# A change to a kernel

A Trainium2 kernel in Tile for eight cores. Each change is traced through the code before it is run; then its result is given, and at the end why.

## The inputs

From the reference program:

~~~python
kernel_name = 'mk_decoder_postln_d1_seqx_r8_94738b'
~~~

The reference program's inputs, by name, type and shape, before any split over the cores:

~~~text
x: bfloat16 [8, 256, 128]
ctx_1024: bfloat16 [8, 512, 128]
L0_attn_Wq: bfloat16 [128, 128]
L0_attn_bq: bfloat16 [128]
L0_attn_Wk: bfloat16 [128, 128]
L0_attn_bk: bfloat16 [128]
L0_attn_Wv: bfloat16 [128, 128]
L0_attn_bv: bfloat16 [128]
L0_attn_Wo: bfloat16 [128, 128]
L0_attn_bo: bfloat16 [128]
L0_xattn_Wq: bfloat16 [128, 128]
L0_xattn_bq: bfloat16 [128]
L0_xattn_Wk: bfloat16 [128, 128]
L0_xattn_bk: bfloat16 [128]
L0_xattn_Wv: bfloat16 [128, 128]
L0_xattn_bv: bfloat16 [128]
L0_xattn_Wo: bfloat16 [128, 128]
L0_xattn_bo: bfloat16 [128]
L0_ffn_router_w: bfloat16 [8, 128]
L0_ffn_gate_w: bfloat16 [8, 352, 128]
L0_ffn_up_w: bfloat16 [8, 352, 128]
L0_ffn_down_w: bfloat16 [8, 128, 352]
~~~

## The kernel

This version passes the check below.

~~~python
import numpy as np
import concourse.bass as bass
import concourse.tile as tile
from concourse import mybir
from concourse.libnrt import PhysicalAddress, get_dma_mask_from_physical, logical_to_physical_core_id
F32 = mybir.dt.float32
BF16 = mybir.dt.bfloat16
F16 = mybir.dt.float16
I32 = mybir.dt.int32
U32 = mybir.dt.uint32
ACT = mybir.ActivationFunctionType
ALU = mybir.AluOpType
AX = mybir.AxisListType
ET = mybir.EngineType
GROUPS = [list(range(8))]
N_TOK = 256
N_CTX = 512
D = 128
H = 16
E = 8
NE = 8
FF = 352
SCALE = float(1.0 / np.sqrt(8.0))
SHIFT1 = -14.0
SHIFT2 = -5.0
EPS = 1e-5
MAGIC = 1594953841.7
RA = -2.2533051957380437
RB = 2.282518791203062
REC_LO, REC_HI = 1.0 / 32768.0, 20.0
EPS_LO, EPS_HI = 1e-30, 1e20
def input_shard_spec():
    ax = ("core_a", "core_b", "hbm")
    return {
        "x": (ax, None, None),
        "ctx_1024": (ax, None, None),
        "L0_ffn_gate_w": (ax, None, None),
        "L0_ffn_up_w": (ax, None, None),
        "L0_ffn_down_w": (ax, None, None),
    }
def kernel(tc, ins, outs):
    nc = tc.nc
    out = outs[0]
    with (
        tc.sbuf_pool(name="cst", bufs=1) as cst,
        tc.sbuf_pool(name="wrk", bufs=2) as wrk,
        tc.psum_pool(name="pmm", bufs=1) as pmm,
        tc.psum_pool(name="pav", bufs=1) as pav,
        tc.psum_pool(name="psc", bufs=3) as psc,
        tc.manual_schedule(engines={ET.PE, ET.Activation, ET.DVE}),
    ):
        def mm_tile(shape, dtype=F32, name="mm"):
            return pmm.tile(shape, dtype, tag="mm", name=name)
        turn = [0]
        held = []
        def sc_tile(shape, dtype=F32, name="sc", slot=None):
            k = turn[0] % 3 if slot is None else slot
            if k in held:
                k = (k + 1) % 3
            turn[0] = k + 1
            return psc.tile(shape, dtype, tag="sc%d" % k, name=name, bufs=1)
        V, S, T, G = nc.vector, nc.scalar, nc.tensor, nc.gpsimd
        a = "L0_attn_"
        b = "L0_xattn_"
        def row(key):
            return ins[key][:].rearrange("(o d) -> o d", o=1)
        def col(key):
            return ins[key][:].rearrange("(p o) -> p o", o=1)
        def c(shape, dtype, name):
            return cst.tile(shape, dtype, name=name)
        x_sb = c([128, 2, D], BF16, "x_sb")
        nc.sync.dma_start(out=x_sb[:], in_=ins["x"][0].rearrange("(p t) d -> p t d", t=2))
        W = {}
        def load_w(eng, key, name):
            W[name] = c([D, D], BF16, name)
            eng.dma_start(out=W[name][:], in_=ins[key][:, :])
        load_w(nc.scalar, a + "Wk", "wk")
        bq_c = c([128, 1], BF16, "bq_c")
        nc.sync.dma_start(out=bq_c[:], in_=col(a + "bq"))
        load_w(nc.scalar, a + "Wq", "wq")
        rw_sb = c([NE, D], BF16, "rw_sb")
        nc.scalar.dma_start(out=rw_sb[:], in_=ins["L0_ffn_router_w"][:, :])
        load_w(nc.sync, a + "Wv", "wv")
        load_w(nc.sync, a + "Wo", "wo")
        ctx_sb = c([128, 4, D], BF16, "ctx_sb")
        nc.sync.dma_start(out=ctx_sb[:], in_=ins["ctx_1024"][0].rearrange("(p t) d -> p t d", t=4))
        load_w(nc.sync, b + "Wk", "wkx")
        load_w(nc.sync, b + "Wq", "wqx")
        load_w(nc.sync, b + "Wv", "wvx")
        S.preload_act_table_set("natural_log_exp_and_others")
        ones = c([128, 128], BF16, "ones")
        V.memset(ones[:], 1.0)
        idb = c([128, 128], BF16, "idb")
        G.memset(idb[:], 1.0)
        G.affine_select(out=idb[:], in_=idb[:], compare_op=ALU.is_equal, fill=0.0, base=0,
                        pattern=[[-1, 128]], channel_multiplier=1)
        ip = c([128, 1], I32, "ip")
        G.iota(ip[:], pattern=[[0, 1]], base=0, channel_multiplier=1)
        idf = c([128, 128], F32, "idf")
        bv_c = c([128, 1], BF16, "bv_c")
        G.dma_start(out=bv_c[:], in_=col(a + "bv"))
        bo_r = c([128, D], BF16, "bo_r")
        V.memset(bo_r[:], 0.0)
        G.dma_start(out=bo_r[0:1, :], in_=row(a + "bo"))
        bqx_r = c([1, D], BF16, "bqx_r")
        G.dma_start(out=bqx_r[:], in_=row(b + "bq"))
        bvx_r = c([128, D], BF16, "bvx_r")
        V.memset(bvx_r[:], 0.0)
        G.dma_start(out=bvx_r[0:1, :], in_=row(b + "bv"))
        iota8 = c([128, NE], U32, "iota8")
        G.iota(iota8[:], pattern=[[1, NE]], base=0, channel_multiplier=0)
        wox = c([128, D], BF16, "wox")
        nc.sync.dma_start(out=wox[:], in_=ins[b + "Wo"][:, :])
        box_c = c([128, 1], BF16, "box_c")
        nc.sync.dma_start(out=box_c[:], in_=col(b + "bo"))
        gu_n = c([128, 2, 3, D], BF16, "gu_n")
        dn_n = c([128, 384], BF16, "dn_n")
        V.memset(gu_n[:, :, 2, :], 0.0)
        V.memset(dn_n[:, 352:384], 0.0)
        for k, key in enumerate(("L0_ffn_gate_w", "L0_ffn_up_w")):
            for i, n in enumerate((128, 128, 96)):
                nc.sync.dma_start(out=gu_n[0:n, k, i, :], in_=ins[key][0, i * 128:i * 128 + n, :])
        for i in range(4):
            nc.sync.dma_start(out=dn_n[32 * i:32 * i + 32, 0:352], in_=ins["L0_ffn_down_w"][0, 32 * i:32 * i + 32, :])
        eps_t = c([128, 1], F32, "eps_t")
        V.memset(eps_t[:], EPS)
        warm = mm_tile([128, 4, 128], name="warm")
        def warm_up(n):
            for i in range(n):
                T.matmul(warm[:, i % 4, :], lhsT=ones[:], rhs=ones[:], start=True, stop=True)
        warm_up(18)
        one0 = c([128, 128], BF16, "one0")
        V.memset(one0[:], 0.0)
        V.memset(one0[0:1, :], 1.0)
        v2 = c([128, 2, D + 1], F32, "v2")
        V.memset(v2[:, :, D:], 1.0)
        v_aug = c([128, 4, H, 32], F16, "v_aug")
        bq_pad = c([128, 4, 4, 4, E], BF16, "bq_pad")
        V.memset(bq_pad[:], 0.0)
        wq_rep = c([128, 4, 4, 4, E], BF16, "wq_rep")
        wk_rep = c([128, 4, 4, 4, E], BF16, "wk_rep")
        def gje(t):
            return t[:].rearrange("p (j g e) -> p g j e", g=4, j=4)
        for src, dst in ((W["wkx"], wk_rep), (W["wqx"], wq_rep)):
            for r in range(4):
                G.tensor_copy(out=dst[:, :, :, r, :], in_=gje(src))
        for r in range(4):
            G.tensor_copy(out=bq_pad[0:1, :, :, r, :], in_=gje(bqx_r))
        G.memset(v_aug[:].rearrange("p t h e -> p (t h e)").bitcast(F32),
                 float(np.array([0x3C003C00], dtype=np.uint32).view(np.float32)[0]))
        p = sc_tile([128, 256], BF16)
        for t in range(2):
            T.transpose(p[:, t * 128:(t + 1) * 128], x_sb[:, t, :], idb[:])
        warm_up(3)
        xT = c([128, 256], BF16, "xT")
        V.tensor_copy(out=xT[:], in_=p[:])
        bq_f = c([128, 1], F32, "bq_f")
        V.tensor_copy(out=bq_f[:], in_=bq_c[:])
        pk = sc_tile([128, 256], name="pk")
        T.matmul(pk[:], lhsT=W["wk"][:], rhs=xT[:], start=True, stop=True)
        pq = sc_tile([128, 256], name="pq")
        T.matmul(pq[:], lhsT=W["wq"][:], rhs=xT[:], start=True, stop=True)
        pv = sc_tile([128, 256], name="pv")
        T.matmul(pv[:], lhsT=W["wv"][:], rhs=xT[:], start=True, stop=True)
        warm_up(3)
        kT = c([128, 256], F32, "kT")
        S.activation(kT[:], pk[:], ACT.Copy)
        qT = c([128, 256], F32, "qT")
        V.tensor_scalar(out=qT[:, 0:128], in0=pq[:, 0:128], scalar1=bq_f[:], scalar2=SCALE, op0=ALU.add, op1=ALU.mult)
        bv_f = c([128, 1], F32, "bv_f")
        V.tensor_copy(out=bv_f[:], in_=bv_c[:])
        V.tensor_scalar(out=qT[:, 128:], in0=pq[:, 128:], scalar1=bq_f[:], scalar2=SCALE, op0=ALU.add, op1=ALU.mult)
        wo_f = c([128, 128], F32, "wo_f")
        V.tensor_copy(out=wo_f[:], in_=W["wo"][:])
        vT = c([128, 256], F32, "vT")
        S.activation(vT[:], pv[:], ACT.Identity, bias=bv_f[:])
        P1 = c([128, 2, 2, 128], F32, "P1")
        def self_scores(t):
            ss = sc_tile([128, 256], name="ss")
            for k in range(2):
                T.matmul(ss[:, k * 128:(k + 1) * 128], lhsT=kT[:, k * 128:(k + 1) * 128],
                         rhs=qT[:, t * 128:(t + 1) * 128], start=True, stop=True)
            return ss
        def self_exp(t, ss):
            S.activation(P1[:, t].rearrange("p a b -> p (a b)"), ss[:], ACT.Exp, bias=SHIFT1)
        ss0 = self_scores(0)
        self_exp(0, ss0)
        rb = c([D, D + NE], BF16, "rb")
        rwl = c([D, NE], BF16, "rwl")
        ra_f = c([128, D + NE], F32, "ra_f")
        box_bc = c([128, 128], BF16, "box_bc")
        woT = c([128, 128], BF16, "woT")
        rsum = c([NE, 1], F32, "rsum")
        rmean = c([NE, 1], F32, "rmean")
        rwc = c([NE, D], F32, "rwc")
        G.tensor_copy(out=rb[:, 0:D], in_=idb[:])
        G.tensor_copy(out=ra_f[:, 0:D], in_=wox[:])
        G.tensor_copy(out=box_bc[:], in_=box_c[:].to_broadcast([128, 128]))
        V.tensor_copy(out=idf[:], in_=idb[:])
        V.tensor_reduce(out=rsum[:], in_=rw_sb[:], axis=AX.X, op=ALU.add)
        V.tensor_scalar(out=rmean[:], in0=rsum[:], scalar1=1.0 / D, scalar2=None, op0=ALU.mult)
        V.tensor_scalar(out=rwc[:], in0=rw_sb[:], scalar1=rmean[:], scalar2=None, op0=ALU.subtract)
        pvp = [sc_tile([128, 128], name="pvp0"), sc_tile([128, 128], name="pvp1")]
        for t in range(2):
            T.matmul(pvp[t][:], lhsT=one0[:], rhs=bo_r[:], start=True, stop=False)
            T.matmul(pvp[t][:], lhsT=vT[:, t * 128:(t + 1) * 128], rhs=wo_f[:], start=False, stop=True)
        V.tensor_copy(out=v2[:, 0, 0:D], in_=pvp[0][:])
        S.activation(v2[:, 1, 0:D], pvp[1][:], ACT.Copy)
        pc = sc_tile([128, 512], BF16, name="pc")
        for t in range(4):
            T.transpose(pc[:, t * 128:(t + 1) * 128], ctx_sb[:, t, :], idb[:])
        cT = c([128, 512], BF16, "cT")
        S.activation(cT[:], pc[:], ACT.Copy)
        def self_out(t, po):
            for k in range(2):
                T.matmul(po[:], lhsT=P1[:, t, k, :], rhs=v2[:, k, :], start=(k == 0), stop=(k == 1))
        def ln_stats(z, name):
            st = wrk.tile([128, 6], F32, tag=name + "st", name=name + "st")
            V.bn_stats(out=st[:], in_=z)
            mv = wrk.tile([128, 2], F32, tag=name + "mv", name=name + "mv")
            V.bn_aggr(out=mv[:], in_=st[:])
            return mv
        def rstd_act(mv, name, eps):
            lnv = wrk.tile([128, 1], F32, tag=name + "ln", name=name + "ln")
            S.activation(lnv[:], mv[:, 1:2], ACT.Ln, bias=eps)
            rs = wrk.tile([128, 1], F32, tag=name + "rs", name=name + "rs")
            S.activation(rs[:], lnv[:], ACT.Exp, scale=-0.5)
            return rs
        def rstd_steps(v, name, sign=0.0):
            y = wrk.tile([128, 1], F32, tag=name + "y", name=name + "y")
            V.tensor_scalar(out=y[:].bitcast(I32), in0=v[:].bitcast(I32), scalar1=-0.5, scalar2=MAGIC - sign,
                            op0=ALU.mult, op1=ALU.add)
            yield y
            tt = wrk.tile([128, 1], F32, tag=name + "t", name=name + "t")
            V.scalar_tensor_tensor(out=tt[:], in0=y[:], scalar=v[:], in1=y[:], op0=ALU.mult, op1=ALU.mult)
            yield y
            u = wrk.tile([128, 1], F32, tag=name + "u", name=name + "u")
            V.scalar_tensor_tensor(out=u[:], in0=tt[:], scalar=RA, in1=tt[:], op0=ALU.add, op1=ALU.mult)
            yield y
            r = wrk.tile([128, 1], F32, tag=name + "r", name=name + "r")
            V.scalar_tensor_tensor(out=r[:], in0=u[:], scalar=RB, in1=y[:], op0=ALU.add, op1=ALU.mult)
            yield r
        def rstd_seed(mv, name):
            v = wrk.tile([128, 1], F32, tag=name + "v", name=name + "v")
            V.tensor_scalar(out=v[:], in0=mv[:, 1:2], scalar1=EPS, scalar2=None, op0=ALU.add)
            return v
        l1z, l1m, l1e, l1r = {}, {}, {}, {}
        def run(gen, n=99):
            for _ in range(n):
                if next(gen, "end") == "end":
                    break
        recs = c([128, 34], F32, "recs")
        def self_ln(t, po):
            z = wrk.tile([128, 128], F32, tag="z1", name="z1")
            V.scalar_tensor_tensor(out=z[:], in0=x_sb[:, t, :], scalar=po[:, D:D + 1], in1=po[:, 0:D],
                                   op0=ALU.mult, op1=ALU.add)
            l1z[t] = z
            yield
            s6 = wrk.tile([128, 6], F32, tag="l1st", name="l1st")
            V.bn_stats(out=s6[:], in_=z[:])
            epsd = recs[:, 32 + t:33 + t]
            V.tensor_scalar(out=epsd, in0=po[:, D:D + 1], scalar1=po[:, D:D + 1], scalar2=EPS,
                            op0=ALU.mult, op1=ALU.mult)
            l1e[t] = epsd
            yield
            mv = wrk.tile([128, 2], F32, tag="l1mv", name="l1mv")
            V.bn_aggr(out=mv[:], in_=s6[:])
            l1m[t] = mv
            yield
        def self_rstd(t):
            v = wrk.tile([128, 1], F32, tag="l1v", name="l1v")
            V.tensor_scalar(out=v[:], in0=l1m[t][:, 1:2], scalar1=l1e[t], scalar2=None, op0=ALU.add)
            yield
            for y in rstd_steps(v, "l1"):
                yield
            l1r[t] = y
        def x1_of(z, mv, rs):
            x1 = wrk.tile([128, 128], F32, tag="x1", name="x1")
            V.tensor_scalar(out=x1[:], in0=z[:], scalar1=mv[:, 0:1], scalar2=rs[:], op0=ALU.subtract, op1=ALU.mult)
            return x1
        x1T = [None, None]
        q_sb = [c([128, 4, 128], BF16, "q%d" % t) for t in range(2)]
        def x1_transposed(t, x1, alloc):
            p = alloc([128, 128])
            T.transpose(p[:], x1[:], idf[:])
            x1_split(t, p)
        def x1_split(t, p):
            xh = c([128, 128], BF16, "x1h%d" % t)
            xl = c([128, 128], BF16, "x1l%d" % t)
            V.tensor_copy(out=xh[:], in_=p[:])
            V.tensor_tensor(out=xl[:], in0=p[:], in1=xh[:], op=ALU.subtract)
            x1T[t] = (xh, xl)
        def q_proj(t, tile_, gs=range(4), first=0, parts=(0, 1, 2)):
            lhs = (bq_pad, wq_rep, wq_rep)
            rhs = (ones,) + x1T[t]
            for i in parts:
                for g in gs:
                    T.matmul(tile_[:, g, :], lhsT=lhs[i][:, g].rearrange("p j r e -> p (j r e)"), rhs=rhs[i][:],
                             start=(i == 0 and g == first), stop=(i == 2), skip_group_check=True)
        def q_split(t, tile_, gs, between=None, eng=None):
            qh = wrk.tile([128, 4, 128], BF16, tag="qh", name="qh")
            if eng is V:
                V.tensor_copy(out=qh[:, gs, :], in_=tile_[:, gs, :])
            else:
                S.activation(qh[:, gs, :], tile_[:, gs, :], ACT.Copy)
            if between is not None:
                run(between, 1)
            V.scalar_tensor_tensor(out=q_sb[t][:, gs, :], in0=qh[:, gs, :], scalar=nmask[:], in1=tile_[:, gs, :],
                                   op0=ALU.mult, op1=ALU.add)
        k_sb = [c([128, N_CTX], BF16, "k%d" % g) for g in range(4)]
        def k_mm(g, pk=None):
            if pk is None:
                pk = sc_tile([128, 512], name="pkx")
            T.matmul(pk[:], lhsT=wk_rep[:, g].rearrange("p j r e -> p (j r e)"), rhs=cT[:], start=True, stop=True)
            return pk
        def k_low(g, kh, pk, cs=slice(0, 512)):
            V.scalar_tensor_tensor(out=k_sb[g][:, cs], in0=kh[:, cs], scalar=nmaskk[:], in1=pk[:, cs],
                                   op0=ALU.mult, op1=ALU.add)
        pr = mm_tile([128, 128], name="pr")
        T.transpose(pr[:, 0:NE], rwc[:], idf[0:NE, 0:NE])
        po0 = pav.tile([128, D + 1], F32, tag="av", name="po0")
        self_out(0, po0)
        nmask = c([128, 1], F32, "nmask")
        nmaskk = c([128, 1], F32, "nmaskk")
        ipb = c([128, 1], I32, "ipb")
        ipk = c([128, 1], I32, "ipk")
        V.tensor_scalar(out=ipb[:], in0=ip[:], scalar1=16, scalar2=None, op0=ALU.bitwise_and)
        V.tensor_scalar(out=ipk[:], in0=ip[:], scalar1=8, scalar2=None, op0=ALU.bitwise_and)
        V.tensor_scalar(out=nmask[:], in0=ipb[:], scalar1=-1.0 / 16, scalar2=None, op0=ALU.mult)
        V.tensor_scalar(out=nmaskk[:], in0=ipk[:], scalar1=-1.0 / 8, scalar2=None, op0=ALU.mult)
        V.tensor_copy(out=rb[:, D:], in_=pr[:, 0:NE])
        pk0 = k_mm(0)
        ss1 = self_scores(1)
        V.tensor_tensor(out=rwl[:], in0=pr[:, 0:NE], in1=rb[:, D:], op=ALU.subtract)
        prw = mm_tile([128, 128], BF16, name="prw")
        T.transpose(prw[:], wox[:], idb[:])
        run(self_ln(0, po0))
        nlow = c([128, 128], BF16, "nlow")
        V.tensor_scalar(out=nlow[:], in0=idb[:], scalar1=nmaskk[:], scalar2=None, op0=ALU.mult)
        V.tensor_copy(out=woT[:], in_=prw[:])
        kh0 = wrk.tile([128, 512], BF16, tag="kh", name="kh")
        S.activation(kh0[:], pk0[:], ACT.Copy)
        rs0 = rstd_act(l1m[0], "l1", l1e[0])
        k_low(0, kh0, pk0, slice(0, 192))
        self_exp(1, ss1)
        x1 = x1_of(l1z[0], l1m[0], rs0)
        k_low(0, kh0, pk0, slice(192, 512))
        pk1 = pav.tile([128, 512], F32, tag="av", name="pk1")
        k_mm(1, pk1)
        prx = mm_tile([128, NE], name="prx")
        T.matmul(prx[:], lhsT=woT[:], rhs=rb[:, D:], start=True, stop=False)
        T.matmul(prx[:], lhsT=woT[:], rhs=rwl[:], start=False, stop=True)
        V.tensor_copy(out=ra_f[:, D:], in_=prx[:])
        p_x1 = sc_tile([128, 128], name="px1")
        pk2 = sc_tile([128, 512], name="pkx")
        pk3 = sc_tile([128, 512], name="pkx")
        kh1 = wrk.tile([128, 512], BF16, tag="kh", name="kh")
        S.activation(kh1[:], pk1[:], ACT.Copy)
        x1_transposed(0, x1, lambda shape: p_x1)
        k_mm(3, pk3)
        k_mm(2, pk2)
        kh3 = wrk.tile([128, 512], BF16, tag="kh", name="kh")
        S.activation(kh3[:], pk3[:], ACT.Copy)
        kh2 = wrk.tile([128, 512], BF16, tag="kh2", name="kh2")
        S.activation(kh2[:], pk2[:], ACT.Copy)
        k_low(1, kh1, pk1)
        pq0 = mm_tile([128, 4, 128], name="pq0")
        q_proj(0, pq0)
        T.matmul(pk2[:], lhsT=nlow[:], rhs=kh2[:], start=False, stop=True, skip_group_check=True)
        pvx = pav.tile([128, 4, 128], F32, tag="av", name="pvx")
        for t in range(4):
            T.matmul(pvx[:, t, :], lhsT=one0[:], rhs=bvx_r[:], start=True, stop=False)
            T.matmul(pvx[:, t, :], lhsT=cT[:, t * 128:(t + 1) * 128], rhs=W["wvx"][:], start=False, stop=True)
        k_low(3, kh3, pk3)
        q_split(0, pq0, slice(0, 1))
        S.activation(k_sb[2][:], pk2[:], ACT.Copy)
        S.activation(v_aug[:, :, :, 0:E], pvx[:].rearrange("p t (h e) -> p t h e", e=E), ACT.Copy)
        q_split(0, pq0, slice(1, 4), eng=V)
        av = [None, None]
        px = {}
        st = [{}, {}]
        def filler(t, g, n):
            if (t, g) not in px:
                px[t, g] = [sc_tile([128, 2, 4, 128], name="psx") for _ in range(2)]
            for i in range(n):
                T.matmul(px[t, g][0][:, 0, i % 4, :], lhsT=ones[:], rhs=ones[:], start=True, stop=True)
        def scores(t, g, mT=None, js=range(4)):
            filler(t, g, 0)
            tiles = px[t, g]
            for kc in range(4):
                for j in js:
                    h = 4 * j + g
                    if mT is not None:
                        T.matmul(tiles[j // 2][:, j % 2, kc, :], lhsT=sel[:, h:h + 1].to_broadcast([128, 128]),
                                 rhs=mT[:], start=True, stop=False)
                    T.matmul(tiles[j // 2][:, j % 2, kc, :],
                             lhsT=k_sb[g][32 * j:32 * j + 32, kc * 128:(kc + 1) * 128],
                             rhs=q_sb[t][32 * j:32 * j + 32, g, :], start=mT is None, stop=True)
        def exps(t, g, i, bias=SHIFT2):
            P = wrk.tile([128, 2, 4, 128], F16, tag="Px", name="Px", bufs=6)
            S.activation(P[:], px[t, g][i][:], ACT.Exp, bias=bias, scale=SCALE)
            px[t, g][i] = P
        ov = [c([128, 4, 4, E], F32, "ov%d" % t) for t in range(2)]
        avp = {}
        def av_tile(shape, dtype=F32, name="av"):
            return pav.tile(shape, dtype, tag="av", name=name)
        def avs(t, g, alloc=av_tile):
            p = alloc([128, 128], name="avx")
            for kc in range(4):
                for j in range(4):
                    T.matmul(p[32 * j:32 * j + 32, :], lhsT=v_aug[:, kc, 4 * j + g, :],
                             rhs=px[t, g][j // 2][:, j % 2, kc, :], start=(kc == 0), stop=(kc == 3))
            avp[t, g] = p
        tqs = [c([128, 4, 4, 32], F32, "tq%d" % t) for t in range(2)]
        def tq(t, g):
            V.transpose(tqs[t][:, g].rearrange("p a b -> p (a b)"), avp[t, g][:])
        def norm(t, g0, g1):
            k = 16 * t + 4 * g0
            n = g1 - g0
            rec = recs[:, k:k + 4 * n].rearrange("p (g b o) -> p g b o", b=4, o=1)
            V.reciprocal(out=rec, in_=tqs[t][:, g0:g1, :, E:E + 1])
            yield
            V.tensor_tensor(out=ov[t][:, :, g0:g1, :].rearrange("p b g e -> p g b e"), in0=tqs[t][:, g0:g1, :, 0:E],
                            in1=rec.to_broadcast([128, n, 4, E]), op=ALU.mult)
            yield
        def o_T(t):
            st[t]["oT"] = c([128, 128], F32, "oT%d" % t)
            V.transpose(st[t]["oT"][:], ov[t][:].rearrange("p b g e -> p (b g e)"))
        wall = c([128, NE, 6 * 128], BF16, "wall")
        wv4 = wall[:].rearrange("p e (c i) -> p e c i", i=128)
        wall_d = c([128, NE, 384], BF16, "wall_d")
        wm = c([128, 9, 128], BF16, "wm")
        def spread(dst, src):
            with tc.collective(replica_groups=GROUPS, shared_outs=[dst[:]], sems=1) as cc:
                (recv,) = cc.sems
                inc = cc.remote_dma_broadcast_einops(
                    dst[:], src.rearrange("p a b -> p (a b)"), remote_sem=recv, repeat="R p f -> S p R f")
                cc.wait_inc(recv, inc, acquire=[dst[:]])
        def side_gu():
            pg = mm_tile([128, 6, 128], BF16, name="gT")
            for i in range(6):
                T.transpose(pg[:, i, :], gu_n[:, i // 3, i % 3, :], idb[:])
            yield
            V.tensor_copy(out=wm[:, 0:6, :], in_=pg[:])
            spread(wall, wm[:, 0:6, :])
            yield
        def side_dn():
            pd = av_tile([128, 3, 128], BF16, name="dT")
            for i in range(3):
                T.transpose(pd[:, i, :], dn_n[:, i * 128:(i + 1) * 128], idb[:])
            yield
            V.tensor_copy(out=wm[:, 6:9, :], in_=pd[:])
            spread(wall_d, wm[:, 6:9, :])
            yield
        def z_base(t, alloc):
            xh, xl = x1T[t]
            zz = alloc([128, D + NE], name="zz")
            lg = zz[:, D:]
            T.matmul(zz[:], lhsT=box_bc[:], rhs=rb[:], start=True, stop=False)
            T.matmul(zz[:], lhsT=xh[:], rhs=rb[:], start=False, stop=False)
            T.matmul(zz[:], lhsT=xl[:], rhs=rb[:], start=False, stop=False)
            T.matmul(lg, lhsT=box_bc[:], rhs=rwl[:], start=False, stop=False, skip_group_check=True)
            T.matmul(lg, lhsT=xh[:], rhs=rwl[:], start=False, stop=False, skip_group_check=True)
            st[t]["zz"], st[t]["lg"] = zz, lg
        def z_out(t):
            T.matmul(st[t]["zz"][:], lhsT=st[t]["oT"][:], rhs=ra_f[:], start=False, stop=True)
        def route(t, act=False):
            zz, lg = st[t]["zz"], st[t]["lg"]
            mx = wrk.tile([128, NE], F32, tag="mx", name="mx")
            V.max(out=mx[:], in_=lg)
            s6 = wrk.tile([128, 6], F32, tag="l2st", name="l2st")
            V.bn_stats(out=s6[:], in_=zz[:, 0:D])
            yield
            ix = wrk.tile([128, NE], U32, tag="ix", name="ix")
            V.max_index(out=ix[:], in_max=mx[:], in_values=lg)
            mv = wrk.tile([128, 2], F32, tag="l2mv", name="l2mv")
            V.bn_aggr(out=mv[:], in_=s6[:])
            yield
            mask = c([128, NE], BF16, "mask%d" % t)
            V.tensor_tensor(out=mask[:], in0=iota8[:], in1=ix[:, 0:1].to_broadcast([128, NE]), op=ALU.is_equal)
            v = rstd_seed(mv, "l2")
            if act:
                zc = wrk.tile([128, 128], F32, tag="l2c", name="l2c")
                S.activation(zc[:], zz[:, 0:D], ACT.Identity, bias=mv[:, 0:1], scale=-1.0)
            st[t]["mask"] = mask
            yield
            steps = rstd_steps(v, "l2", 2.0 ** 31 if act else 0.0)
            next(steps)
            yield
            for y in steps:
                yield
            x2b = c([128, 128], BF16, "x2b%d" % t)
            if act:
                V.tensor_scalar(out=x2b[:], in0=zc[:], scalar1=y[:], scalar2=None, op0=ALU.mult)
            else:
                V.tensor_scalar(out=x2b[:], in0=zz[:, 0:D], scalar1=mv[:, 0:1], scalar2=y[:],
                                op0=ALU.subtract, op1=ALU.mult)
            st[t]["x2"] = x2b
            st[t]["xm"] = c([128, NE, 128], BF16, "xm%d" % t)
        def both(*gens):
            gens = list(gens)
            while gens:
                gens = [q for q in gens if next(q, "end") != "end"]
        def m_T(t, alloc, e0=0, e1=NE):
            if e0 == 0:
                st[t]["mp"] = alloc([128, NE, 128], BF16, name="mT")
            for e in range(e0, e1):
                T.transpose(st[t]["mp"][:, e, :], st[t]["mask"][:, e:e + 1].to_broadcast([128, 128]), idb[:])
        def x2_T(t, alloc):
            p = alloc([128, 128], BF16, name="x2T")
            T.transpose(p[:], st[t]["x2"][:], idb[:])
            st[t]["x2p"] = p
        def x2_copy(t, eng=V):
            x2T = c([128, 128], BF16, "x2T%d" % t)
            if eng is S:
                S.activation(x2T[:], st[t]["x2p"][:], ACT.Copy)
            else:
                V.tensor_copy(out=x2T[:], in_=st[t]["x2p"][:])
            st[t]["x2T"] = x2T
        def m_copy(t, i):
            if i == 0:
                st[t]["M"] = c([128, NE, 128], BF16, "M%d" % t)
            S.activation(st[t]["M"][:, 4 * i:4 * i + 4, :], st[t]["mp"][:, 4 * i:4 * i + 4, :], ACT.Copy)
        def xmask(t, i, m, x):
            V.tensor_tensor(out=st[t]["xm"][:, 4 * i:4 * i + 4, :], in0=st[t][m][:, 4 * i:4 * i + 4, :],
                            in1=st[t][x][:, None, :].to_broadcast([128, 4, 128]), op=ALU.mult)
        def gate_up(t, ci, k, tiles, es=range(NE)):
            if "gu" not in st[t]:
                st[t]["gu"] = {}
                st[t]["sg"] = c([128, 384], BF16, "sg%d" % t)
                st[t]["hh"] = c([128, 384], BF16, "hh%d" % t)
            if es[0] == 0 and tiles is not None:
                p = tiles(ci)
                st[t]["gu"][ci, k] = p[:, k, :]
                st[t]["gu"][ci, 1] = p[:, 1, :]
            for e in es:
                T.matmul(st[t]["gu"][ci, k], lhsT=wv4[:, e, 3 * k + ci, :],
                         rhs=st[t]["xm"][:, e, :], start=(e == 0), stop=(e == NE - 1))
        def silu(t, ci):
            S.activation(st[t]["sg"][:, ci * 128:(ci + 1) * 128], st[t]["gu"][ci, 0], ACT.Silu)
        def hmul(t, ci):
            cs = slice(ci * 128, (ci + 1) * 128)
            V.tensor_tensor(out=st[t]["hh"][:, cs], in0=st[t]["sg"][:, cs], in1=st[t]["gu"][ci, 1], op=ALU.mult)
        def hmask(t, ci, i, eng=V):
            if "hm" not in st[t]:
                st[t]["hm"] = c([128, 3, NE, 128], BF16, "hm%d" % t)
            h = st[t]["hh"][:, None, ci * 128:(ci + 1) * 128].to_broadcast([128, 4, 128])
            eng.tensor_tensor(out=st[t]["hm"][:, ci, 4 * i:4 * i + 4, :], in0=st[t]["M"][:, 4 * i:4 * i + 4, :], in1=h,
                              op=ALU.mult)
        def y_start(t, alloc):
            if alloc is not None:
                st[t]["y"] = alloc([128, 128], name="y%d" % t)
            T.matmul(st[t]["y"][:], lhsT=st[t]["x2T"][:], rhs=idb[:], start=True, stop=False)
        def down(t, ci, i, stop=False, n0=0, n1=4):
            for e in range(4 * i + n0, 4 * i + n1):
                T.matmul(st[t]["y"][:], lhsT=st[t]["hm"][:, ci, e, :], rhs=wall_d[:, e, ci * 128:(ci + 1) * 128],
                         start=False, stop=stop and e == 4 * i + 3)
        mine = c([128, 2, 128], BF16, "mine")
        every = c([128, 8, 2, 128], BF16, "every")
        l3s = [c([128, 6], F32, "l3s%d" % t) for t in range(2)]
        def ln3_stats(t):
            V.bn_stats(out=l3s[t][:], in_=st[t]["y"][:])
        def ln3(t):
            mv = wrk.tile([128, 2], F32, tag="l3mv", name="l3mv")
            V.bn_aggr(out=mv[:], in_=l3s[t][:])
            zc = wrk.tile([128, 128], F32, tag="l3c", name="l3c")
            S.activation(zc[:], st[t]["y"][:], ACT.Identity, bias=mv[:, 0:1], scale=-1.0)
            yield
            v = rstd_seed(mv, "l3")
            yield
            for y in rstd_steps(v, "l3", 2.0 ** 31):
                yield
            if t == 0:
                S.activation(mine[:, t, :], zc[:], ACT.Copy, scale=y[:])
            else:
                V.tensor_scalar(out=mine[:, t, :], in0=zc[:], scalar1=y[:], scalar2=None, op0=ALU.mult)
            yield
        flag = c([1, 1], I32, "flag")
        bad = c([128, 34], BF16, "bad")
        def check1(k0, k1, lo, hi):
            cl = wrk.tile([128, k1 - k0], F32, tag="cl", name="cl")
            V.tensor_scalar(out=cl[:], in0=recs[:, k0:k1], scalar1=lo, scalar2=hi, op0=ALU.max, op1=ALU.min)
            yield
            V.tensor_tensor(out=bad[:, k0:k1], in0=cl[:], in1=recs[:, k0:k1], op=ALU.not_equal)
            yield
        sel = c([128, H], BF16, "sel")
        G.tensor_tensor(out=sel[:], in0=idb[:, 0:H], in1=idb[:, H:2 * H], op=ALU.add)
        def again():
            held.append(slot_m)
            S.preload_act_table_set("natural_log_exp_and_others")
            for t in range(2):
                y = st[t]["y"]
                st[t].clear()
                st[t]["y"] = y
            for t in range(2):
                ps = sc_tile([128, 256])
                T.matmul(ps[:], lhsT=qT[:, t * 128:(t + 1) * 128], rhs=kT[:], start=True, stop=True)
                mx = wrk.tile([128, 1], F32, tag="fmx", name="fmx")
                V.tensor_reduce(out=mx[:], in_=ps[:], axis=AX.X, op=ALU.max)
                nm = wrk.tile([128, 1], F32, tag="fnm", name="fnm")
                V.tensor_scalar(out=nm[:], in0=mx[:], scalar1=-1.0, scalar2=None, op0=ALU.mult)
                P = wrk.tile([128, 256], F32, tag="fP", name="fP")
                S.activation(P[:], ps[:], ACT.Exp, bias=nm[:])
                pt = sc_tile([128, 2, 128])
                for k in range(2):
                    T.transpose(pt[:, k, :], P[:, k * 128:(k + 1) * 128], idf[:])
                V.tensor_copy(out=P1[:, t], in_=pt[:])
                po = sc_tile([128, D + 1])
                self_out(t, po)
                run(self_ln(t, po))
                run(self_rstd(t))
                x1_transposed(t, x1_of(l1z[t], l1m[t], l1r[t]), sc_tile)
                pq = sc_tile([128, 4, 128])
                q_proj(t, pq)
                q_split(t, pq, slice(0, 4), eng=V)
            for t in range(2):
                mx = wrk.tile([128, H], F32, tag="fmh", name="fmh")
                for g in range(4):
                    for j in range(4):
                        ps = sc_tile([128, N_CTX])
                        T.matmul(ps[:], lhsT=q_sb[t][32 * j:32 * j + 32, g, :], rhs=k_sb[g][32 * j:32 * j + 32, :],
                                 start=True, stop=True)
                        h = 4 * j + g
                        V.tensor_reduce(out=mx[:, h:h + 1], in_=ps[:], axis=AX.X, op=ALU.max)
                nm = wrk.tile([128, 128], BF16, tag="fnh", name="fnh")
                V.memset(nm[:], 0.0)
                V.tensor_scalar(out=nm[:, 0:H], in0=mx[:], scalar1=-1.0, scalar2=None, op0=ALU.mult)
                V.scalar_tensor_tensor(out=nm[:, H:2 * H], in0=mx[:], scalar=-1.0, in1=nm[:, 0:H],
                                       op0=ALU.mult, op1=ALU.subtract)
                pt = sc_tile([128, 128], BF16)
                T.transpose(pt[:], nm[:], idb[:])
                mT = wrk.tile([128, 128], BF16, tag="fmT", name="fmT")
                V.tensor_copy(out=mT[:], in_=pt[:])
                px.clear()
                for g in range(4):
                    scores(t, g, mT)
                    for i in range(2):
                        exps(t, g, i, bias=0.0)
                    avs(t, g, sc_tile)
                    tq(t, g)
                run(norm(t, 0, 4))
                o_T(t)
                z_base(t, sc_tile)
                z_out(t)
                run(route(t))
                m_T(t, sc_tile)
                m_copy(t, 0)
                m_copy(t, 1)
                x2_T(t, sc_tile)
                xmask(t, 0, "M", "x2p")
                xmask(t, 1, "M", "x2p")
                x2_copy(t)
            S.preload_act_table_set("silu_and_others")
            for t in range(2):
                for ci in range(3):
                    gate_up(t, ci, 0, gu_tile)
                    gate_up(t, ci, 1, None)
                    silu(t, ci)
                    hmul(t, ci)
                    hmask(t, ci, 0)
                    hmask(t, ci, 1)
            for t in range(2):
                y_start(t, None)
                for ci in range(3):
                    down(t, ci, 0)
                    down(t, ci, 1, stop=ci == 2)
            ln3_stats(0)
        def gu_tile(ci, slot=None):
            return sc_tile([128, 2, 128], name="gu", slot=slot)
        def gu_mm(ci):
            return mm_tile([128, 2, 128], name="gu")
        scores(0, 0)
        exps(0, 0, 0)
        exps(0, 0, 1)
        filler(0, 1, 8)
        po1 = mm_tile([128, D + 1], name="po1")
        self_out(1, po1)
        scores(0, 1)
        run(self_ln(1, po1))
        avs(0, 0)
        sg = side_gu()
        run(sg, 1)
        filler(0, 2, 4)
        sr = self_rstd(1)
        run(sr, 1)
        tq(0, 0)
        run(sr)
        exps(0, 1, 0)
        exps(0, 1, 1)
        x1 = x1_of(l1z[1], l1m[1], l1r[1])
        run(sg)
        scores(0, 2)
        p_x1 = av_tile([128, 128], name="px1")
        T.transpose(p_x1[:], x1[:], idf[:])
        x1_split(1, p_x1)
        exps(0, 2, 0)
        exps(0, 2, 1)
        filler(0, 3, 5)
        pq1 = mm_tile([128, 4, 128], name="pq1")
        q_proj(1, pq1, parts=(0,))
        scores(0, 3)
        q_proj(1, pq1, parts=(1, 2))
        q_split(1, pq1, slice(0, 1), eng=V)
        avs(0, 1)
        tq(0, 1)
        def tq_later():
            tq(0, 2)
            yield
        exps(0, 3, 0)
        exps(0, 3, 1)
        scores(1, 0)
        avs(0, 2)
        q_split(1, pq1, slice(1, 4), between=tq_later(), eng=V)
        exps(1, 0, 0)
        exps(1, 0, 1)
        filler(1, 1, 5)
        avs(0, 3)
        scores(1, 1)
        tq(0, 3)
        run(norm(0, 0, 4))
        o_T(0)
        z_base(0, mm_tile)
        sd = side_dn()
        run(sd, 1)
        z_out(0)
        run(sd)
        run(check1(32, 34, EPS_LO, EPS_HI))
        exps(1, 1, 0)
        exps(1, 1, 1)
        scores(1, 2)
        avs(1, 0)
        r0 = route(0)
        run(r0, 3)
        tq(1, 0)
        run(r0, 2)
        avs(1, 1)
        exps(1, 2, 0)
        exps(1, 2, 1)
        slot_m = turn[0] % 3
        slot_a, slot_b = (slot_m + 1) % 3, (slot_m + 2) % 3
        px[1, 3] = [sc_tile([128, 2, 4, 128], name="psx", slot=slot_a)]
        scores(1, 3, js=(0, 1))
        m_T(0, lambda shape, dtype, name: sc_tile(shape, dtype, name, slot=slot_m), 0, 4)
        run(r0)
        tq(1, 1)
        x2_T(0, mm_tile)
        m_T(0, None, 4, 8)
        px[1, 3].append(sc_tile([128, 2, 4, 128], name="psx", slot=slot_b))
        scores(1, 3, js=(2, 3))
        x2_copy(0)
        avs(1, 2)
        xmask(0, 0, "mp", "x2T")
        xmask(0, 1, "mp", "x2T")
        tq(1, 2)
        gate_up(0, 0, 0, gu_mm)
        gate_up(0, 0, 1, None, range(0, 5))
        run(norm(1, 0, 3))
        exps(1, 3, 0)
        exps(1, 3, 1)
        S.preload_act_table_set("silu_and_others")
        avs(1, 3)
        tq(1, 3)
        run(norm(1, 3, 4))
        o_T(1)
        gate_up(0, 0, 1, None, range(5, 8))
        gate_up(0, 1, 0, lambda ci: gu_tile(ci, slot_a))
        silu(0, 0)
        hmul(0, 0)
        m_copy(0, 0)
        z_base(1, lambda shape, name: sc_tile(shape, name=name, slot=slot_b))
        gate_up(0, 1, 1, None, range(0, 4))
        z_out(1)
        gate_up(0, 1, 1, None, range(4, 8))
        m_copy(0, 1)
        hmask(0, 0, 0)
        hmask(0, 0, 1, G)
        gate_up(0, 2, 0, gu_mm)
        y_start(0, lambda shape, name: sc_tile(shape, name=name, slot=slot_m))
        silu(0, 1)
        r1 = route(1, act=True)
        run(r1, 3)
        m_T(1, av_tile)
        m_copy(1, 0)
        m_copy(1, 1)
        down(0, 0, 0)
        hmul(0, 1)
        hmask(0, 1, 1, G)
        gate_up(0, 2, 1, None)
        ch = check1(0, 32, REC_LO, REC_HI)
        run(r1, 1)
        run(ch, 1)
        run(r1, 1)
        run(ch)
        G.tensor_reduce(out=flag[:], in_=bad[:], axis=AX.XYZWC, op=ALU.max)
        run(r1)
        down(0, 0, 1, n1=1)
        x2_T(1, lambda shape, dtype, name: sc_tile(shape, dtype, name, slot=slot_a))
        down(0, 0, 1, n0=1)
        silu(0, 2)
        hmask(0, 1, 0)
        down(0, 1, 0)
        xmask(1, 0, "M", "x2p")
        xmask(1, 1, "M", "x2p")
        x2_copy(1, S)
        down(0, 1, 1)
        hmul(0, 2)
        hmask(0, 2, 1, G)
        hmask(0, 2, 0)
        gate_up(1, 0, 0, lambda ci: gu_tile(ci, slot_b))
        silu(1, 0)
        gate_up(1, 0, 1, gu_mm)
        hmul(1, 0)
        hmask(1, 0, 0)
        hmask(1, 0, 1)
        gate_up(1, 1, 0, lambda ci: gu_tile(ci, slot_a))
        silu(1, 1)
        gate_up(1, 1, 1, lambda ci: av_tile([128, 2, 128], name="gu"))
        hmul(1, 1)
        hmask(1, 1, 0)
        hmask(1, 1, 1)
        gate_up(1, 2, 0, lambda ci: gu_tile(ci, slot_b))
        silu(1, 2)
        gate_up(1, 2, 1, gu_mm)
        down(0, 2, 0)
        down(0, 2, 1, stop=True)
        y_start(1, av_tile)
        hmul(1, 2)
        hmask(1, 2, 0)
        ln3_stats(0)
        hmask(1, 2, 1)
        down(1, 0, 0)
        down(1, 0, 1)
        down(1, 1, 0)
        down(1, 1, 1)
        down(1, 2, 0)
        down(1, 2, 1, stop=True)
        rv = nc.values_load(flag[:], engines=(ET.PE, ET.Activation, ET.DVE))
        with tc.If(rv != 0, preferred_fallthrough_block=False):
            again()
        ln3_stats(1)
        both(ln3(0), ln3(1))
        NODE0 = {r: logical_to_physical_core_id(r, 0) for r in range(8)}
        total = sum(bin(get_dma_mask_from_physical(NODE0[r], NODE0[0])).count("1") for r in range(8))
        with tc.collective(replica_groups=GROUPS, shared_outs=[every[:]], sems=1) as cc:
            for arm in tc.SwitchCoreId([ET.Pool, ET.SP]):
                rank = arm.logical % 8
                dst = logical_to_physical_core_id(arm.logical - rank, arm.node_id_4)
                pa = PhysicalAddress.from_phys(dst, node_id=arm.node_id_4)
                cc.remote_dma(every[:, rank], mine[:], remote_sem=cc.sems[0], pid=pa.pnc, routing_id=pa.rid,
                              dma_engine_mask=get_dma_mask_from_physical(arm.pa.phys, dst))
                if rank == 0:
                    cc.wait_inc(cc.sems[0], total, acquire=[every[:]])
                    nc.sync.dma_start(out=out[:, :, :].rearrange("b (p t) d -> p b t d", t=2), in_=every[:])
~~~

## The check

Each version is built for the chip and then run in the instruction-level simulator with its race detector on. The run must end, and the outputs must be finite and agree with the reference within bounds. A version can fail by a data race, a semaphore race, a deadlock, NaN or inf, wrong values, a read of memory that it has not written, or a refusal by the build. The simulator fills memory that was never written with NaN and refuses most reads of bytes that still belong to an earlier tile. Tile gives a tile its slot at its first write; tiles of one tag take their slots in the order in which the code first writes them, while other ready work may be reordered; a deadlock over slots is found when the kernel is built.

## Change 1, to the kernel above

~~~diff
--- before.py
+++ after.py
@@ -51,13 +51,13 @@
     ):
         def mm_tile(shape, dtype=F32, name="mm"):
             return pmm.tile(shape, dtype, tag="mm", name=name)
-        turn = [0]
+        turn, step = [0], [1]
         held = []
         def sc_tile(shape, dtype=F32, name="sc", slot=None):
             k = turn[0] % 3 if slot is None else slot
             if k in held:
-                k = (k + 1) % 3
-            turn[0] = k + 1
+                k = (k + step[0]) % 3
+            turn[0] = k + step[0]
             return psc.tile(shape, dtype, tag="sc%d" % k, name=name, bufs=1)
         V, S, T, G = nc.vector, nc.scalar, nc.tensor, nc.gpsimd
         a = "L0_attn_"
@@ -329,6 +329,8 @@
         V.tensor_scalar(out=nmask[:], in0=ipb[:], scalar1=-1.0 / 16, scalar2=None, op0=ALU.mult)
         V.tensor_scalar(out=nmaskk[:], in0=ipk[:], scalar1=-1.0 / 8, scalar2=None, op0=ALU.mult)
         V.tensor_copy(out=rb[:, D:], in_=pr[:, 0:NE])
+        slot_0 = turn[0] % 3
+        slot_1, slot_2 = (slot_0 + 1) % 3, (slot_0 + 2) % 3
         pk0 = k_mm(0)
         ss1 = self_scores(1)
         V.tensor_tensor(out=rwl[:], in0=pr[:, 0:NE], in1=rb[:, D:], op=ALU.subtract)
@@ -351,15 +353,15 @@
         T.matmul(prx[:], lhsT=woT[:], rhs=rb[:, D:], start=True, stop=False)
         T.matmul(prx[:], lhsT=woT[:], rhs=rwl[:], start=False, stop=True)
         V.tensor_copy(out=ra_f[:, D:], in_=prx[:])
-        p_x1 = sc_tile([128, 128], name="px1")
-        pk2 = sc_tile([128, 512], name="pkx")
-        pk3 = sc_tile([128, 512], name="pkx")
+        pk3 = sc_tile([128, 512], name="pkx", slot=slot_2)
+        k_mm(3, pk3)
+        p_x1 = sc_tile([128, 128], name="px1", slot=slot_1)
+        pk2 = sc_tile([128, 512], name="pkx", slot=slot_0)
         kh1 = wrk.tile([128, 512], BF16, tag="kh", name="kh")
         S.activation(kh1[:], pk1[:], ACT.Copy)
         x1_transposed(0, x1, lambda shape: p_x1)
-        k_mm(3, pk3)
         k_mm(2, pk2)
-        kh3 = wrk.tile([128, 512], BF16, tag="kh", name="kh")
+        kh3 = wrk.tile([128, 512], BF16, tag="kh3", name="kh3")
         S.activation(kh3[:], pk3[:], ACT.Copy)
         kh2 = wrk.tile([128, 512], BF16, tag="kh2", name="kh2")
         S.activation(kh2[:], pk2[:], ACT.Copy)
@@ -371,11 +373,12 @@
         for t in range(4):
             T.matmul(pvx[:, t, :], lhsT=one0[:], rhs=bvx_r[:], start=True, stop=False)
             T.matmul(pvx[:, t, :], lhsT=cT[:, t * 128:(t + 1) * 128], rhs=W["wvx"][:], start=False, stop=True)
-        k_low(3, kh3, pk3)
+        k_low(3, kh3, pk3, slice(0, 192))
         q_split(0, pq0, slice(0, 1))
         S.activation(k_sb[2][:], pk2[:], ACT.Copy)
-        S.activation(v_aug[:, :, :, 0:E], pvx[:].rearrange("p t (h e) -> p t h e", e=E), ACT.Copy)
         q_split(0, pq0, slice(1, 4), eng=V)
+        k_low(3, kh3, pk3, slice(192, 512))
+        V.tensor_copy(out=v_aug[:, :, :, 0:E], in_=pvx[:].rearrange("p t (h e) -> p t h e", e=E))
         av = [None, None]
         px = {}
         st = [{}, {}]
@@ -669,10 +672,13 @@
             return sc_tile([128, 2, 128], name="gu", slot=slot)
         def gu_mm(ci):
             return mm_tile([128, 2, 128], name="gu")
-        scores(0, 0)
+        px[0, 0] = [sc_tile([128, 2, 4, 128], name="psx", slot=k) for k in (slot_1, slot_0)]
+        step[0] = -1
+        turn[0] = slot_2
+        scores(0, 0, js=(0, 1))
         exps(0, 0, 0)
+        scores(0, 0, js=(2, 3))
         exps(0, 0, 1)
-        filler(0, 1, 8)
         po1 = mm_tile([128, D + 1], name="po1")
         self_out(1, po1)
         scores(0, 1)
@@ -737,7 +743,7 @@
         exps(1, 2, 0)
         exps(1, 2, 1)
         slot_m = turn[0] % 3
-        slot_a, slot_b = (slot_m + 1) % 3, (slot_m + 2) % 3
+        slot_a, slot_b = (slot_m - 1) % 3, (slot_m - 2) % 3
         px[1, 3] = [sc_tile([128, 2, 4, 128], name="psx", slot=slot_a)]
         scores(1, 3, js=(0, 1))
         m_T(0, lambda shape, dtype, name: sc_tile(shape, dtype, name, slot=slot_m), 0, 4)
~~~

### Trace

1. Hunks in diff order.
 - `sc_tile`: a variable `step` (initially 1) replaces the fixed +1 in the slot walk over tags `sc0`, `sc1`, `sc2`.
 - Before `pk0`: `slot_0`, `slot_1`, `slot_2` are taken from `turn`.
 - `pk3`, `p_x1`, `pk2`: explicit slots, `k_mm(3, pk3)` moved before the x1 transpose, and `kh3` given its own SBUF tag.
 - `k_low(3)` is split at column 192; the `v_aug` copy out of `pvx` moves from ScalarE to VectorE.
 - `px[0, 0]` is allocated by hand, `step` becomes -1, `scores(0, 0)` is split by `js`, and `filler(0, 1, 8)` is dropped.
 - `slot_a` and `slot_b` are computed with minus signs.

2. Slots up to the second hunk, with `step` 1: `p` 0, `pk` 1, `pq` 2, `pv` 0, `ss0` 1, `pvp0` 2, `pvp1` 0, `pc` 1, so `turn[0]` is 2. Then `slot_0` = 2, `slot_1` = 0, `slot_2` = 1. `pk0` takes 2 and `ss1` takes 0, agreeing with the names `slot_0` and `slot_1`. The last holder of slot 1 is `pc`.

3. Does the early `pk3` wait on something later in the code? TensorE, ScalarE and VectorE run in written order under `manual_schedule`, so a backward wait, on something later in the code, could deadlock. `pk3` in slot 1 needs `pc` released, whose only reader is `S.activation(cT[:], pc[:], ACT.Copy)`, far earlier. `k_mm(3, pk3)` reads `wk_rep` and `cT`, both already used by `k_mm(0)`. `p_x1` in slot 0 needs `ss1` released, whose reader is `self_exp(1, ss1)`, written on ScalarE before `kh1`. `pk2` in slot 2 needs `pk0` released: readers are the `kh0` copy and the two `k_low(0, ...)` halves, all written above. The order of first writes per tag matches the code. Every wait points backwards.

4. Is the cross-engine chain there acyclic? TensorE: `k_mm(1)`, the two `prx` matmuls, `k_mm(3)`, x1 transpose, `k_mm(2)`, `q_proj`, the `nlow` matmul, `pvx`. ScalarE: `kh0`, the two rstd activations, exp of `ss1`, `kh1`, `kh3`, `kh2`. VectorE: `x1_of`, second half of `k_low(0)`, the `prx` copy, the x1 split, `k_low(1)`, and on. `q_proj` waits for the x1 split, which waits for the transpose. The `nlow` matmul waits for `kh2`, which waits for `k_mm(2)`. `pvx` (tag `av`) waits for `pk1`'s readers, the `kh1` copy and `k_low(1)`, neither of which needs anything after `q_proj`. No cycle is formed.

5. Does the `nlow` accumulation with `start=False` still meet its own partial sum? `k_mm(2, pk2)` with `start=True` covers all 128 partitions and 512 columns of one bank. The Trainium skill's PSUM page states that a `first_mm` matmul in the same bank and quadrant clears the bits, and that a PE transpose of 1- or 2-byte elements does too. Between them come only `pq0` matmuls, in tag `mm`. `k_mm(3)` is in slot 1, and precedes anyway. The sum adds as intended.

6. Tag `kh3` in `wrk` (bufs 2) holds 512 BF16, 1024 bytes, so 2 KiB per partition is added; the large visible tiles (`wall` 12 KiB, `wall_d` 6 KiB, two `hm` of 6 KiB, six `Px` of 2 KiB) leave the pool far from about 208 KiB. `kh` still has `kh0` and `kh1`. `k_low` reads `kh` by argument, so the new name reaches it.

7. `k_low(3, ...)` writes columns 0:192 and then 192:512, together all 512. Both halves take `kh3` from SBUF and `pk3` from PSUM, one PSUM tensor input, as VectorE requires. Both are written before any `scores(0, 3)`, the first reader of `k_sb[3]`. Between them, `q_split(0, pq0, slice(0, 1))` needs a ScalarE copy that follows `kh2`, which depends on nothing behind it.

8. Is the VectorE copy into `v_aug` legal and complete? The source is fp32 PSUM, the destination is F16 SBUF; the narrow-write rule concerns PSUM destinations. Shapes are [128, 4, 16, 8] on both sides. The GpSimd memset writes the whole of `v_aug` before it in the code, so Tile orders the two writes, and columns 8 to 31 keep 1.0. The next `av` tile is the `avs(0, 0)` output, which waits for this copy; the copy waits on `pvx` matmuls only. It closes.

9. First score tiles: `px[0, 0]` uses slots (0, 2). Slot 0 follows `p_x1`, read by the x1 split. Slot 2 follows `pk2`, read by the `kh2` copy and `S.activation(k_sb[2][:], pk2[:], ACT.Copy)`, both earlier. In `scores(0, 0, js=(0, 1))`, `filler(0, 0, 0)` finds the key and emits nothing. `exps(0, 0, 0)` replaces list entry 0 by the SBUF tile `P`; could the second scores call then write into `P`? With `js=(2, 3)`, `j // 2` is 1, so only entry 1, still PSUM, is written. Each of `js` 0..3 covers four `kc`, so both tiles are fully written before their exp.

10. Row tiles: may two row tiles hit one bank? A `psx` tile is 4096 bytes per partition, two banks, and `j % 2` picks the bank. Inside one call j=0 and j=1 use different banks, as do 2 and 3; repeats with the next `kc` come from the same row tile. Inside one call the warning about different row tiles in one bank does not apply.

11. The walk at `step` -1 from `turn[0]` = 1: `px[0,1]` takes 1, 0; `px[0,2]` 2, 1; `px[0,3]` 0, 2; `px[1,0]` 1, 0; `px[1,1]` 2, 1; `px[1,2]` 0, 2. Python's `-1 % 3` is 2, so negative turns are safe. Slot 1 for `px[0,1][0]` needs both `k_low(3)` halves, written above. Slot 0 for `px[0,1][1]` needs `exps(0, 0, 0)`, written above. `filler(0, 2, 4)` writes slot 2, released by `exps(0, 0, 1)`; the second tile, slot 1, is first written in `scores(0, 2)`, after `exps(0, 1, 0)`. `filler(0, 3, 5)` writes slot 0, released by `exps(0, 1, 1)`. `filler(1, 1, 5)` writes slot 2, last held by `px[0,3][1]`, whose exp is above. A middle trip and the last agree.

12. Dropping `filler(0, 1, 8)` loses only junk results: all later scores there use `start=True` without `mT`. `scores(0, 1)` now makes the allocation through `filler(t, g, 0)`.

13. After `px[1,2]`, `turn[0]` is 1: `slot_m` = 1, `slot_a` = 0, `slot_b` = -1 % 3 = 2. Slot 1 last held `px[1,1][1]`, consumed by `exps(1, 1, 1)`. Slots 0 and 2 hold `px[1,2]` entries 0 and 1, consumed by `exps(1, 2, 0)` and `exps(1, 2, 1)` before `scores(1, 3)`. The three are distinct, so every later explicit `slot=` keeps its role.

14. Branch `again()`: `held` is [1]. The last explicit use is `slot_b` = 2, giving `turn[0]` = 1. The next tile finds 1 held and takes 0; then `turn` -1 gives 2; then 1 is held again, giving 0. The walk alternates 0 and 2 and never touches `st[0]["y"]` in slot 1. A descending walk with another `held` value cannot arise, since only `slot_m` is appended.

15. Weighing: no backward wait, missing writer, bank overlap or illegal operand was found. The riskiest new access is the second `scores(0, 0)` after entry 0 has become an SBUF tile; `tiles[j // 2]` with `js=(2, 3)` closes it. Next is the reversed walk, closed by `slot_a, slot_b = (slot_m - 1) % 3, (slot_m - 2) % 3`. The forecast is a pass, with residual doubt in the tight slot ordering.

Verdict before the run: it passes the check (chance of passing: 92 in 100).

### Result

The version passed the check.

## Why change 1 passed

A near version deadlocked:

~~~text
concourse.bass_interp.DeadlockException: Deadlock detected!
Tile psx_1286 (needed by I-1291, InstMatmult from kernel.py::397) is waiting for a slot of tag 'sc2' of pool 'psc' (bufs=1); all of that tag's slots are held by psx_1285.
If the tiles on a line above must be live at the same time, raise bufs= for their tag or give some of them another tag.
Core 0, ins I-1292, InstMatmult from kernel.py::399 deadlocked waiting for instruction I-1291, InstMatmult from kernel.py::397 to start in instruction I-1292
Core 0, ins I-1293, InstMatmult from kernel.py::397 deadlocked waiting for instruction I-1292, InstMatmult from kernel.py::399 to start in instruction I-1293
[cut]
~~~

From that version to this one:

~~~diff
--- before.py
+++ after.py
@@ -57,5 +57,5 @@
             k = turn[0] % 3 if slot is None else slot
             if k in held:
-                k = (k + 1) % 3
+                k = (k + step[0]) % 3
             turn[0] = k + step[0]
             return psc.tile(shape, dtype, tag="sc%d" % k, name=name, bufs=1)
~~~

The riskiest place is the walk inside `again()`. There `held.append(slot_m)` reserves slot 1, which holds `st[0]["y"]`, and the main path leaves `turn[0]` at 1 after its last `slot_b` tile. With `k = (k + step[0]) % 3` and `step[0] = -1`, the held slot 1 is skipped to 0. `turn[0]` becomes -1, the next tile takes 2, and `turn[0]` is 1 again. The tiles alternate 0, 2, so the two `psx` tiles of one `scores` call get different tags.

The near version skipped upward, `k = (k + 1) % 3`, but still stepped downward. Slot 1 went to 2, `turn[0]` returned to 1, and every `sc_tile` of `again()` took 2. The message shows two of them: `psx_1286` waits for tag `sc2`, held by `psx_1285`. `scores` writes both tiles before either `exps` frees one, and each tag has `bufs=1`. The differing line runs only when `held` is non-empty, hence only in `again()`; likely the first `scores(t, g, mT)` call there.

The deciding rule, one live tile per tag, comes from the code and the message. The original kernel both skipped and stepped by +1, so it alternated too.

On a chip. No chip run of this version is shown, and a pass in the simulator leaves that open.

The trace in hindsight. Step 14 decided it: held 1, start 1, then 0, 2, 0 recounts correctly. It states the alternation but protects only `y`; it does not add that both `psx` tiles of one `scores` call are live together, which is what failed in the near version.

Step 15 is false in "closed by `slot_a, slot_b = (slot_m - 1) % 3, (slot_m - 2) % 3`": the near version has that line and deadlocked; the `held` skip closes the walk.

Step 8 is false in "the copy waits on `pvx` matmuls only": it also follows the GpSimd memset of `v_aug`, as the same step says.

The pass settles the doubt about slot ordering in the build and simulator.

To carry over. When the direction of a rotating slot counter is changed, check that every skip over a reserved slot moves the same way, and walk the rarely taken branch by hand to see that tiles live together get different tags.
